# A change to a kernel

A Trainium2 kernel in raw Bass. Each change is traced through the code before it is run; then its result is given, and at the end why.

## The inputs

From the reference program:

~~~python
kernel_name = 'mk_xattn_ffn_d1_seqx_r2_847cc9'
~~~

The reference program's inputs, by name, type and shape:

~~~text
x: float32 [8, 512, 512]
ctx_1024: float32 [8, 512, 512]
mask_BxSxS2_bk1: bool [8, 512, 512]
L0_xattn_W_merge: float32 [512, 512]
L0_xattn_b_merge: float32 [512]
L0_ffn_clip_x: float32 [1]
L0_ffn_clip_down: float32 [1]
L0_ffn_w_gate: float32 [1408, 512]
L0_ffn_w_up: float32 [1408, 512]
L0_ffn_w_down: float32 [512, 1408]
~~~

## The kernel

This version passes the check below. Parts that the changes do not touch are left out, as marked.

~~~python
from contextlib import ExitStack
import concourse.bass as bass
from concourse import mybir
F32 = mybir.dt.float32
F32R = mybir.dt.float32r
F16 = mybir.dt.float16
BF16 = mybir.dt.bfloat16
U8 = mybir.dt.uint8
ALU = mybir.AluOpType
ACT = mybir.ActivationFunctionType
AX_X = mybir.AxisListType.X
ALL_MAX = bass.bass_isa.ReduceOp.max
P = 128
LOWEST = -3.0e38
MASKED = -1.0e30
ROUND = 12582912.0
QMAX = 127.0
EPS = 1e-5
def cross_attention_ffn(nc, x, context, mask, w_merge, b_merge, clip_x, clip_down,
                        w_gate, w_up, w_down, out):
    B, L, D = x.shape
    I = w_gate.shape[0]
    T = L // P
    NI = I // P
    SCALE = float(D) ** -0.5
    GR = I // B // 2
    DR = D // B
# ... lines 28 to 34 left out
    h_dram = nc.dram_tensor("h_dram", (B, P, NI * L), F32, kind="Internal").ap()
# ... lines 36 to 40 left out
    with ExitStack() as whole:
        def keep(name, shape, dt):
            return whole.enter_context(nc.sbuf_tensor(name, shape, dt))
# ... lines 44 to 47 left out
        gu_scale = keep("gu_scale", [P, 2, NI], F32)
        d_scale = keep("d_scale", [P, D], F32)
        ln2 = keep("ln2", [P, B, 5 * T], F32)
        clips = keep("clips", [P, 2], F32)
# ... lines 52 to 54 left out
        x_back = whole.enter_context(nc.semaphore("x_back"))
        x1_free = whole.enter_context(nc.semaphore("x1_free"))
        def attention():
            with ExitStack() as ctx:
                def sb(name, shape, dt):
                    return ctx.enter_context(nc.sbuf_tensor(name, shape, dt))
                def pb(name, shape, dt):
                    return ctx.enter_context(nc.psum_tensor(name, shape, dt))
                def sem(name):
                    return ctx.enter_context(nc.semaphore(name))
# ... lines 65 to 67 left out
                qT_hi, qT_lo = sb("qT_hi", [P, T, L], F32R), sb("qT_lo", [P, T, L], F32R)
                cT_hi, cT_lo = sb("cT_hi", [P, T, L], F32R), sb("cT_lo", [P, T, L], F32R)
# ... lines 70 to 98 left out
                mm = [pb(f"mm{i}", [P, 512], F32) for i in range(4)]
                tr = [pb(f"tr{i}", [P, 512], F32) for i in range(4)]
                x_in, mask_in, resid_in, w_in = sem("x_in"), sem("mask_in"), sem("resid_in"), sem("w_in")
# ... lines 102 to 105 left out
                t_done, t_hi, t_lo = sem("t_done"), sem("t_hi"), sem("t_lo")
                wm_done, wm_hid, wm_ready = sem("wm_done"), sem("wm_hid"), sem("wm_ready")
                s_done, masked, nmaxed, exped = sem("s_done"), sem("masked"), sem("nmaxed"), sem("exped")
# ... lines 109 to 120 left out
                clip_exp, clip_add, clip_rec, clip_made = (
                    sem("clip_exp"), sem("clip_add"), sem("clip_rec"), sem("clip_made"))
# ... lines 123 to 128 stand in the diff
                    with engine.Fori(0, (B - 1 - tail) // 2) as j:
                        step(2 * j + 1, 1)
# ... lines 131 to 133 left out
                def static(n, k):
                    return isinstance(n, int) and n == k
                def alone(engine):
                    engine.sem_inc(passed, 1)
                @block.sync
                def _(sp):
                    def load_x(n):
                        sp.dma_start(xq[:], x_t[n]).then_inc(x_in, 16)
# ... lines 142 to 151 left out
                    def first():
                        sp.sem_inc(x1_free, 16)
# ... lines 154 to 159 left out
                        sp.dma_start(clips[:, 0:1], clip_x.rearrange("(a d) -> a d", a=1).to_broadcast([P, 1])).then_inc(const_in, 16)
                        sp.dma_start(clips[:, 1:2], clip_down.rearrange("(a d) -> a d", a=1).to_broadcast([P, 1])).then_inc(const_in, 16)
# ... lines 162 to 168 left out
                    def step(n, p):
                        last = static(n, B - 1)
# ... lines 171 to 208 left out
                def _(gp):
# ... lines 210 to 235 left out
                    def step(n, p):
                        last = static(n, B - 1)
# ... lines 238 to 252 left out
                def _(act):
                    def transposed_hi(n, g):
                        act.wait_ge(t_done, 2 * T * n + g + 1)
                        if not static(n, 0) and g in (0, T):
                            act.wait_ge(s_done, T * n)
                        dst = cT_hi if g < T else qT_hi
                        nc.scalar.activation(dst[:, g % T, :], tr[g % 4][:], ACT.Copy).then_inc(t_hi, 1)
# ... lines 260 to 263 left out
                    def probs_hi(n, t):
                        act.wait_ge(rinved, T * n + t + 1)
                        if not static(n, 0) and t == 0:
                            act.wait_ge(g_done, T * n)
                        nc.scalar.activation(p_hi[:, t, :], probs[t % 3][:], ACT.Copy,
                                             scale=rinv[:, t:t + 1]).then_inc(p_hid, 1)
                    def mixed_hi(n, k):
# ... lines 271 to 273 left out
                        nc.scalar.activation(g_hi[:, k, :], mm[k][:], ACT.Copy).then_inc(g_hid, 1)
                    def merge_hi(k):
                        act.wait_ge(wm_done, k + 1)
                        nc.scalar.activation(wm_hi[:, k, :], tr[k][:], ACT.Copy).then_inc(wm_hid, 1)
                    def norm1(n, t):
                        if t == 0:
                            act.wait_ge(nmr1_made, n + 1)
                        nc.scalar.activation(xq[:, t, :], xq[:, t, :], ACT.Identity, bias=nmr1[:, t:t + 1],
# ... lines 282 to 287 left out
                    def weights_round(n, i):
                        if i == 0:
                            act.wait_ge(w_inved, n + 1)
                        part, rows = (wdn[0:DR, :], DR) if i == 4 else (wgu[0:GR, i, :], GR)
                        nc.scalar.activation(part, part, ACT.Identity, bias=rounder[0:rows, :],
                                             scale=w_inv[0:rows, i:i + 1]).then_inc(w_rounded, 1)
                    def weights_out(n, g):
                        act.wait_ge(w_done, 4 * n + g + 1)
                        if g < 2:
                            nc.scalar.activation(
                                gu_T[:, g, :, bass.ds(2 * GR * n, 2 * GR)].rearrange("p h (t r) -> p t h r", t=2),
                                tr[g][:].bitcast(F16)[:, 0:8 * GR].rearrange("p (t h r) -> p t h r", t=2, h=T),
                                ACT.Copy).then_inc(w_out, 1)
                        else:
                            a, b = ((0, DA), (DA, NI))[g - 2]
                            nc.scalar.activation(
                                wd_T[:, a:b, bass.ds(DR * n, DR)],
                                tr[g][:].bitcast(F16)[:, 0:(b - a) * DR].rearrange("p (i r) -> p i r", r=DR),
                                ACT.Copy).then_inc(w_out, 1)
                    def first():
                        act.wait_ge(consts, 6)
                        nc.scalar.activation(expc[:, 0:1], rounder[:], ACT.Identity).then_inc(warmed, 1)
                        for g in range(2 * T):
                            transposed_hi(0, g)
                    def step(n, p):
# ... lines 313 to 329 stand in the diff
                                norm1(n + 1, k)
                        if not start:
                            for i in range(4):
                                weights_round(n, i)
                        context_hi(n, p)
# ... lines 335 to 348 stand in the diff
                            act.wait_ge(warmed, 1)
                            nc.scalar.activation(expc[:], clips[:], ACT.Exp, scale=-1.0).then_inc(clip_exp, 1)
                    steps(act, first, step)
                    for g in range(4):
                        weights_out(B - 1, g)
                @block.vector
                def _(dve):
                    def transposed_lo(n, g):
                        dve.wait_ge(t_hi, 2 * T * n + g + 1)
                        hi, lo = (cT_hi, cT_lo) if g < T else (qT_hi, qT_lo)
                        nc.vector.tensor_tensor(lo[:, g % T, :], tr[g % 4][:], hi[:, g % T, :].bitcast(F32),
                                                ALU.subtract).then_inc(t_lo, 1)
                    def merge_lo(k):
                        dve.wait_ge(wm_hid, k + 1)
                        nc.vector.tensor_tensor(wm_lo[:, k, :], tr[k][:], wm_hi[:, k, :].bitcast(F32),
                                                ALU.subtract).then_inc(wm_ready, 1)
                    def row_stats1(n, a, b):
                        if a == 0:
                            dve.wait_ge(x_in, 16 * (n + 1))
                        for t in range(a, b):
                            nc.vector.bn_stats(st1[:, t, :], xq[:, t, :]).then_inc(stat1, 1)
                        if b < T:
                            return
                        dve.wait_ge(stat1, T * (n + 1))
                        alone(dve)
                        for t in range(T):
                            nc.vector.bn_aggr(mv1[:, t, :], st1[:, t, :]).then_inc(mean1, 1)
                        dve.wait_ge(mean1, T * (n + 1))
                        nc.vector.tensor_scalar_add(ve1[:], mv1[:, :, 1], EPS).then_inc(var1, 1)
                    def row_bias1(n):
# ... lines 379 to 381 left out
                        nc.vector.scalar_tensor_tensor(nmr1[:], mv1[:, :, 0], -1.0, rstd1[:], ALU.mult,
                                                       ALU.mult).then_inc(nmr1_made, 1)
                    def mask_and_max(n, t):
                        dve.wait_ge(s_done, T * n + t + 1)
# ... lines 386 to 390 left out
                        nc.vector.tensor_tensor_reduce(
                            out=probs[t % 3][:], in0=mm[t][:], in1=mneg[:, t, :], scale=1.0, scalar=LOWEST,
                            op0=ALU.add, op1=ALU.max, accum_out=rmax[:, t:t + 1]).then_inc(masked, 1)
                        dve.wait_ge(masked, T * n + t + 1)
                        nc.vector.tensor_scalar(nmax[:, t:t + 1], rmax[:, t:t + 1], -SCALE, None,
                                                ALU.mult).then_inc(nmaxed, 1)
                    def invert_sum(n, t):
                        dve.wait_ge(exped, T * n + t + 1)
                        nc.vector.reciprocal(rinv[:, t:t + 1], rsum[:, t:t + 1]).then_inc(rinved, 1)
                    def probs_lo(n, t):
                        dve.wait_ge(p_hid, T * n + t + 1)
                        nc.vector.scalar_tensor_tensor(p_lo[:, t, :], probs[t % 3][:], rinv[:, t:t + 1],
                                                       p_hi[:, t, :].bitcast(F32), ALU.mult,
                                                       ALU.subtract).then_inc(p_ready, 1)
                    def add_residual(m, k):
# ... lines 406 to 411 left out
                        nc.vector.tensor_tensor_reduce(
                            out=x1[:, k, :], in0=mm[k][:], in1=resid[:, k, :], scale=1.0, scalar=LOWEST,
                            op0=ALU.add, op1=ALU.max, accum_out=row2[:, 2 * T + k:2 * T + k + 1]).then_inc(x1_made, 1)
# ... lines 415 to 417 left out
                    def row_min2(m, k):
                        nc.vector.tensor_reduce(row2[:, 3 * T + k:3 * T + k + 1], x1[:, k, :], AX_X,
                                                ALU.min).then_inc(min2, 1)
                    def keep_rows2(m):
# ... lines 422 to 425 left out
                        dve.wait_ge(row2_made, T * (m + 1))
# ... lines 427 to 432 stand in the diff
                        dve.wait_ge(g_hid, T * n + k + 1)
                        nc.vector.tensor_tensor(g_lo[:, k, :], mm[k][:], g_hi[:, k, :].bitcast(F32),
                                                ALU.subtract).then_inc(g_ready, 1)
                    def weights_amax(n, part):
                        if part == 0:
                            dve.wait_ge(w_in, 48 * (n + 1))
                            if not static(n, 0):
                                alone(dve)
                            nc.vector.tensor_reduce(w_amax[0:GR, 0:4], wgu[0:GR, :, :], AX_X, ALU.max,
                                                    apply_absolute_value=True).then_inc(w_maxed, 1)
                        else:
                            nc.vector.tensor_reduce(w_amax[0:DR, 4:5], wdn[0:DR, :], AX_X, ALU.max,
                                                    apply_absolute_value=True).then_inc(w_maxed, 1)
                    def weights_scale(n):
                        dve.wait_ge(w_maxed, 2 * (n + 1))
                        if not static(n, 0):
                            dve.wait_ge(scale_stored, 48 * n)
                            dve.wait_ge(w_rounded, 5 * n)
                        nc.vector.tensor_scalar(w_scale[:], w_amax[:], 1.0 / QMAX, None, ALU.mult).then_inc(w_scaled, 1)
                        dve.wait_ge(w_scaled, n + 1)
                        nc.vector.reciprocal(w_inv[:], w_scale[:]).then_inc(w_inved, 1)
                    def weights16(n):
# ... lines 455 to 457 left out
                        nc.vector.tensor_scalar(wgu16[0:GR], wgu[0:GR], ROUND, None, ALU.subtract).then_inc(w16, 1)
                        dve.wait_ge(w_rounded, 5 * n + 5)
                        nc.vector.tensor_scalar(wdn16[0:DR], wdn[0:DR], ROUND, None, ALU.subtract).then_inc(w16, 1)
                    def clip_factors():
# ... lines 462 to 466 left out
                        nc.vector.tensor_scalar(sig127[:], sig127[:], 1.0 / QMAX, None, ALU.mult).then_inc(clip_made, 1)
                    def first():
                        dve.sem_inc(row2_free, 1)
                        dve.wait_ge(consts, 6)
                        row_stats1(0, 0, T)
                        row_bias1(0)
                        dve.wait_ge(nmr1_made, 1)
                        for t in range(T):
                            nc.vector.tensor_scalar(xq[:, t, :], xq[:, t, :], rstd1[:, t:t + 1], nmr1[:, t:t + 1],
                                                    ALU.mult, ALU.add).then_inc(q_ready, 1)
                        for g in range(2 * T):
                            transposed_lo(0, g)
                    def step(n, p):
                        last, start = static(n, B - 1), static(n, 0)
                        if not start:
# ... lines 482 to 508 stand in the diff
                            if not start:
                                add_residual(n - 1, k)
                                row_stats2(n - 1, k)
# ... lines 512 to 527 stand in the diff
                            clip_factors()
                    steps(dve, first, step)
                    weights16(B - 1)
# ... lines 531 to 537 stand in the diff
                    def transposes(n, p, g):
                        if g < T:
                            pe.wait_ge(c_in[p], 16 * ((n + 2 - p) // 2) if isinstance(n, int) else (n + 2 - p) * 8)
                            if static(n, 1):
                                pe.wait_ge(wm_ready, g + 1)
                            elif not static(n, 0):
                                pe.wait_ge(w_out, 4 * (n - 2) + g + 1)
                            src = cx[p]
                        else:
                            if g == T:
                                pe.wait_ge(q_ready, T * (n + 1))
                            src = xq
                        if static(n, 0):
                            if g >= 4:
                                pe.wait_ge(t_lo, g - 3)
                        else:
                            pe.wait_ge(t_lo, 2 * T * n + g - 3)
                        for t in range(T):
# ... lines 556 to 575 stand in the diff
                            pe.wait_ge(g_ready, T * (m + 1))
                        if not static(m, B - 1):
                            pe.wait_ge(masked, T * (m + 1) + k + 1)
                        product(mm[k], c_hi, c_lo, g_hi, g_lo, k, o_done)
                    def mixed(n, k):
# ... lines 581 to 586 left out
                        product(mm[k], p_hi, p_lo, wm_hi, wm_lo, k, g_done)
                    def weights(n, g):
# ... lines 589 to 592 left out
                        bank = tr[g][:].bitcast(F16)
                        if g < 2:
                            for t in range(2):
                                for h in range(T):
                                    at = (t * T + h) * GR
                                    last = nc.tensor.transpose(bank[:, at:at + GR],
                                                               wgu16[0:GR, 2 * g + t, h * P:(h + 1) * P],
                                                               ident16[0:GR, 0:GR])
                        else:
                            a, b = ((0, DA), (DA, NI))[g - 2]
                            for i in range(a, b):
                                last = nc.tensor.transpose(bank[:, (i - a) * DR:(i - a + 1) * DR],
                                                           wdn16[0:DR, i * P:(i + 1) * P], ident16[0:DR, 0:DR])
                        last.then_inc(w_done, 1)
                    def merge_transpose(k):
                        if k == 0:
                            pe.wait_ge(wm_in, 16)
                        for o in range(T):
                            last = nc.tensor.transpose(tr[k][:, o * P:(o + 1) * P],
                                                       x1[:, o, k * P:(k + 1) * P], ident[:])
                        last.then_inc(wm_done, 1)
# ... lines 614 to 617 left out
                    def step(n, p):
                        last, start = static(n, B - 1), static(n, 0)
# ... lines 620 to 626 left out
                        for k in range(T):
                            if not last:
                                transposes(n + 1, 1 - p, k)
                            if not start:
                                merged(n - 1, k)
# ... lines 632 to 638 stand in the diff
                                mixed(n, k)
                    steps(pe, first, step)
                    for k in range(T):
                        merged(B - 1, k)
                        weights(B - 1, k)
# ... lines 644 to 649 stand in the diff
            NP = len(PIECES)
            with ExitStack() as ctx:
                def sb(name, shape, dt):
                    return ctx.enter_context(nc.sbuf_tensor(name, shape, dt))
                def pb(name, shape, dt):
                    return ctx.enter_context(nc.psum_tensor(name, shape, dt))
                def sem(name):
                    return ctx.enter_context(nc.semaphore(name))
                hid = sb("hid", [P, SLOTS, NI * L], F32)
                xr = [xq, x1]
                y16 = sb("y16", [P, 2 * NI * L], F16)
                hq = [y16[:, i * NI * L:(i + 1) * NI * L].rearrange("p (i l) -> p i l", i=NI) for i in range(2)]
                xi = y16[:, 0:T * D].rearrange("p (t d) -> p t d", t=T)
                xT = [y16[:, (1 + i) * T * D:(2 + i) * T * D].rearrange("p (h l) -> p h l", h=T) for i in range(2)]
                silu = [y16[:, 3 * T * D + 2 * i * L:3 * T * D + 2 * (i + 1) * L].bitcast(F32) for i in range(3)]
                SILU_AT = [i % 2 for i in range(NI - 1)] + [(NI - 1) % 2 if NI % 2 == 0 else 2]
                y = sb("y", [P, T, D], F32)
                rounder = sb("rounder2", [P, 1], F32)
                far = sb("far", [P, B * T], F32)
# ... lines 669 to 680 stand in the diff
                yb = [*gu, *tp]
                x_in = [sem("fx_in0"), sem("fx_in1")]
                const_set, far_made = sem("const_set"), sem("far_made")
                top_made, top_all, scaled, inverted, q_set, mul_set = (
                    sem("top_made"), sem("top_all"), sem("scaled"), sem("inverted"), sem("q_set"), sem("mul_set"))
                affine, clipped, ints, turned, xT_out = (
                    sem("affine"), sem("clipped"), sem("ints"), sem("turned"), sem("xT_out"))
                gate_done, up_done, silu_done, hidden = (
                    sem("gate_done"), sem("up_done"), sem("silu_done"), sem("hidden"))
                hmaxed, hrun, slot_free, slot_full = sem("hmaxed"), sem("hrun"), sem("slot_free"), sem("slot_full")
                h_rounded, h_upper, h_int, down_done = (
                    sem("h_rounded"), sem("h_upper"), sem("h_int"), sem("down_done"))
                r_in, stored = [sem("r_in0"), sem("r_in1")], [sem("stored0"), sem("stored1")]
                y_scaled, y_added, last_added = sem("y_scaled"), sem("y_added"), sem("last_added")
                warmed = sem("f_warmed")
# ... lines 696 to 702 left out
                def static(n, k):
                    return isinstance(n, int) and n == k
# ... lines 705 to 713 stand in the diff
                    with engine.Fori(0, (B - 2 * peel) // 2) as j:
                        step(2 * j + peel, peel % 2)
                        step(2 * j + peel + 1, (peel + 1) % 2)
                    for n in range(B - peel, B):
                        step(n, n % 2)
# ... lines 719 to 744 stand in the diff
                        else:
# ... lines 746 to 753 stand in the diff
                    sp.wait_ge(stored[0], 16 * (B // 2))
                    sp.wait_ge(stored[1], 16 * (B // 2 - 1 + T))
# ... lines 756 to 766 stand in the diff
                                                    ALU.add).then_inc(y_added, 1)
                    for s in range(2):
                        step(s, s)
                    with gp.Fori(0, (B - 4) // 2) as j:
# ... lines 771 to 774 left out
                def _(act):
                    def layer_norm(b, p):
# ... lines 777 to 792 stand in the diff
                    def take_gate(b, i):
                        act.wait_ge(gate_done, NI * b + i + 1)
                        if not static(b, 0) or i >= 2:
                            act.wait_ge(hidden, NI * b + i - 1)
                        elif static(b, 0):
# ... lines 798 to 804 stand in the diff
                        last = static(b, B - 1)
                        for i in range(NI):
                            take_gate(b, i)
                            if i == 0 and not last:
                                layer_norm(b + 1, 1 - p)
                            if i == 8 and not last:
# ... lines 811 to 817 stand in the diff
                                                 scale=inv[:, 1:2]).then_inc(h_rounded, 1)
                    act.wait_ge(inverted, 2)
# ... lines 820 to 822 left out
                def _(dve):
                    def scale_of(i):
                        dve.wait_ge(top_all, i + 1)
                        nc.vector.tensor_tensor(scl[:, i:i + 1], top[:, i:i + 1], sig127[:, i:i + 1],
                                                ALU.mult).then_inc(scaled, 1)
                        dve.wait_ge(scaled, i + 1)
# ... lines 829 to 835 stand in the diff
                    dve.wait_ge(far_made, 4)
                    nc.vector.tensor_tensor(rows(far), rows(far), rstd, ALU.mult).then_inc(far_made, 1)
                    dve.wait_ge(far_made, 5)
                    nc.vector.tensor_reduce(tops[:, 0:1], far[:], AX_X, ALU.max).then_inc(top_made, 1)
                    scale_of(0)
                    dve.wait_ge(inverted, 1)
                    nc.vector.tensor_scalar(rows(q_mul), rstd, inv[:, 0:1], None, ALU.mult).then_inc(q_set, 1)
# ... lines 843 to 858 stand in the diff
                        dve.wait_ge(up_done, NI * b + i + 1)
                        if i == 0:
                            dve.wait_ge(slot_free, 16 * b + 16)
                        nc.vector.scalar_tensor_tensor(hid[:, b % SLOTS, i * L:(i + 1) * L], gu[2 * (i % 3) + 1][:],
                                                       gu_mul[:, 1, i:i + 1], silu[SILU_AT[i]], ALU.mult,
                                                       ALU.mult).then_inc(hidden, 1)
                    def largest_hidden(b, k):
                        lo, hi = MAXED[k]
                        dve.wait_ge(hidden, NI * b + hi)
# ... lines 868 to 881 stand in the diff
                        largest_hidden(b, NM - 1)
# ... lines 883 to 890 stand in the diff
                        for k, (a, b) in enumerate(PIECES):
                            dve.wait_ge(h_rounded, NP * s + k + 1)
                            if k == 0 and not (static(s, 0) or static(s, 1)):
                                dve.wait_ge(down_done, T * (s - 1))
                            nc.vector.tensor_scalar(hq[p][:, a:b, :].rearrange("p i l -> p (i l)"),
                                                    hid[:, slot2(s), a * L:b * L], ROUND, QMAX, ALU.subtract,
                                                    ALU.min).then_inc(h_upper, 1)
                            dve.wait_ge(h_upper, NP * s + k + 1)
                            nc.vector.tensor_scalar(hq[p][:, a:b, :], hq[p][:, a:b, :], -QMAX - 1.0, None,
                                                    ALU.max).then_inc(h_int, 1)
                    def scale_down(s, p):
                        for t in range(T):
                            dve.wait_ge(down_done, T * s + t + 1)
                            if static(s, 0):
                                dve.wait_ge(mul_set, 2)
                            else:
                                dve.wait_ge(y_added, T * (s - 1) + t + 1)
                            nc.vector.tensor_tensor(y[:, t, :], yb[T * p + t][:], d_mul[:], ALU.mult).then_inc(y_scaled, 1)
                    def down_step(s, p):
                        clip_hidden(s, p)
                        if not static(s, 0):
# ... lines 912 to 918 stand in the diff
                        nc.vector.tensor_tensor(y[:, t, :], yb[T * p + t][:], d_mul[:], ALU.mult).then_inc(y_scaled, 1)
                        dve.wait_ge(y_scaled, T * (B - 1) + t + 1)
                        nc.vector.tensor_tensor(xr[p][:, t, :], y[:, t, :], xr[p][:, t, :], ALU.add).then_inc(last_added, 1)
                @block.tensor
                def _(pe):
                    def turn(b, p):
                        for g in range(2):
                            if not static(b, 0):
                                pe.wait_ge(xT_out, 2 * (b - 1) + g + 1)
                            bank = tp[g][:].bitcast(F16)
                            for t in range(T):
                                if g == 0 and t % (T // 2) == 0:
                                    pe.wait_ge(ints, 2 * b + t // (T // 2) + 1)
                                for h in range(2):
                                    last = nc.tensor.transpose(bank[:, h * L + t * P:h * L + (t + 1) * P],
                                                               xi[:, t, (2 * g + h) * P:(2 * g + h + 1) * P],
                                                               ident16[:])
                            last.then_inc(turned, 1)
                    def gate_up(b, p, i):
                        if i == 0:
                            pe.wait_ge(xT_out, 2 * (b + 1))
                        before = i - 3 if i >= 3 else max(k for k in range(NI) if k % 3 == i) - NI
                        if before >= 0 or not static(b, 0):
                            pe.wait_ge(hidden, NI * b + before + 1)
                        for g, done in enumerate((gate_done, up_done)):
                            for h in range(T):
                                last = nc.tensor.matmul(gu[2 * (i % 3) + g][:], gu_T[:, g, h, i * P:(i + 1) * P],
                                                        xT[p][:, h, :], start=h == 0, stop=h == T - 1)
                            last.then_inc(done, 1)
# ... lines 948 to 954 left out
                    def down(s, p):
# ... lines 956 to 960 left out
                        for i, t in order:
# ... lines 962 to 969 left out
                            last = nc.tensor.matmul(yb[T * p + t][:], hq[p][:, i, t * P:(t + 1) * P],
# ... lines 971 to 997 left out
~~~

## The check

Each version is built for the chip and then run in the instruction-level simulator with its race detector on. The run must end, and the outputs must be finite and agree with the reference within bounds. A version can fail by a data race, a semaphore race, a deadlock, NaN or inf, wrong values, a read of memory that it has not written, or a refusal by the build. The simulator fills memory that was never written with NaN and refuses most reads of bytes that still belong to an earlier tile.

## Change 1, to the kernel above

~~~diff
--- before.py
+++ after.py
@@ -123,6 +123,7 @@
                 warmed = sem("warmed")
                 passed = sem("passed")
                 block = ctx.enter_context(nc.Block())
+                Q1_AFTER = ((), (0, 1), (2,), (3,))
                 def steps(engine, first, step, tail=1):
                     first()
                     step(0, 0)
@@ -313,17 +314,11 @@
                         last, start = static(n, B - 1), static(n, 0)
                         for t in range(T):
                             exps(n, t)
-                            if t:
-                                probs_hi(n, t - 1)
-                                if start:
-                                    merge_hi(t - 1)
-                                else:
-                                    weights_out(n - 1, t - 1)
-                        probs_hi(n, T - 1)
-                        if start:
-                            merge_hi(T - 1)
-                        else:
-                            weights_out(n - 1, T - 1)
+                            probs_hi(n, t)
+                            if start:
+                                merge_hi(t)
+                            else:
+                                weights_out(n - 1, t)
                         for k in range(T):
                             if not last:
                                 transposed_hi(n + 1, k)
@@ -335,14 +330,15 @@
                         for k in range(T):
                             if start:
                                 mixed_hi(n, k)
-                                transposed_hi(n + 1, T + k)
+                                for g in Q1_AFTER[k]:
+                                    transposed_hi(n + 1, T + g)
                             else:
                                 if not last:
                                     transposed_hi(n + 1, T + k)
                                 mixed_hi(n, k)
-                        if start:
-                            for i in range(4):
-                                weights_round(n, i)
+                            if start and k >= 2:
+                                weights_round(n, 2 * k - 4)
+                                weights_round(n, 2 * k - 3)
                         weights_round(n, 4)
                         if start:
                             act.wait_ge(const_in, 48)
@@ -427,6 +423,8 @@
                         dve.wait_ge(ve2_free, m + 1)
                         nc.vector.tensor_scalar_add(ve2[:], row2[:, 0:2 * T].rearrange("p (t two) -> p t two", two=2)[:, :, 1],
                                                     EPS).then_inc(var2, 1)
+                        if static(m, B - 1):
+                            row_min2(m, T - 1)
                         dve.wait_ge(min2, T * (m + 1))
                         nc.vector.tensor_copy(ln2[:, m, 0:4 * T], row2[:]).then_inc(row2_free, 1)
                     def mixed_lo(n, k):
@@ -482,27 +480,21 @@
                             weights16(n - 1)
                         for t in range(T):
                             mask_and_max(n, t)
-                            if t:
-                                invert_sum(n, t - 1)
-                            if t == 1 and not last:
-                                row_stats1(n + 1, 0, 2)
-                            if t == 2 and not last:
-                                row_stats1(n + 1, 2, T)
-                            if t == 3 and not start:
+                            if start:
+                                merge_lo(t)
+                            elif t < 2 and not last:
+                                row_stats1(n + 1, 2 * t, 2 * t + 2)
+                            elif t == 2:
                                 weights_amax(n, 0)
-                            if t:
-                                probs_lo(n, t - 1)
-                                if start:
-                                    merge_lo(t - 1)
-                        invert_sum(n, T - 1)
+                            invert_sum(n, t)
+                            probs_lo(n, t)
+                        if start:
+                            row_stats1(n + 1, 0, T)
                         if not last:
                             row_bias1(n + 1)
                         if not start:
                             weights_amax(n, 1)
                             weights_scale(n)
-                        probs_lo(n, T - 1)
-                        if start:
-                            merge_lo(T - 1)
                         for k in range(T):
                             if not last:
                                 transposed_lo(n + 1, k)
@@ -512,16 +504,17 @@
                         for k in range(T):
                             if start:
                                 mixed_lo(n, k)
-                                transposed_lo(n + 1, T + k)
+                                for g in Q1_AFTER[k]:
+                                    transposed_lo(n + 1, T + g)
+                                if k < 2:
+                                    weights_amax(n, k)
+                                if k == 1:
+                                    weights_scale(n)
                             else:
                                 if not last:
                                     transposed_lo(n + 1, T + k)
                                 mixed_lo(n, k)
                                 row_min2(n - 1, k)
-                        if start:
-                            weights_amax(n, 0)
-                            weights_amax(n, 1)
-                            weights_scale(n)
                         if not start:
                             keep_rows2(n - 1)
                         if start:
@@ -531,7 +524,8 @@
                     for k in range(T):
                         add_residual(B - 1, k)
                         row_stats2(B - 1, k)
-                        row_min2(B - 1, k)
+                        if k:
+                            row_min2(B - 1, k - 1)
                     keep_rows2(B - 1)
                 @block.tensor
                 def _(pe):
@@ -556,20 +550,22 @@
                             last = nc.tensor.transpose(tr[g % 4][:, t * P:(t + 1) * P],
                                                        src[:, t, (g % T) * P:(g % T + 1) * P], ident[:])
                         last.then_inc(t_done, 1)
-                    def product(bank, a_hi, a_lo, b_hi, b_lo, m, done):
+                    def product(bank, a_hi, a_lo, b_hi, b_lo, m, done, as_split=False):
                         cols = slice(m * P, (m + 1) * P)
                         for t in range(T):
+                            if as_split:
+                                pe.wait_ge(t_lo, T + t + 1)
                             nc.tensor.matmul(bank[:], a_hi[:, t, cols], b_hi[:, t, :], start=t == 0, stop=False)
                             nc.tensor.matmul(bank[:], a_hi[:, t, cols], b_lo[:, t, :], start=False, stop=False)
                             last = nc.tensor.matmul(bank[:], a_lo[:, t, cols], b_hi[:, t, :], start=False,
                                                     stop=t == T - 1)
                         last.then_inc(done, 1)
                     def scores(n, k):
-                        if k == 0:
+                        if k == 0 and not static(n, 0):
                             pe.wait_ge(t_lo, 2 * T * (n + 1))
                         if not static(n, 0):
                             pe.wait_ge(g_ready, T * (n - 1) + k + 1)
-                        product(mm[k], qT_hi, qT_lo, cT_hi, cT_lo, k, s_done)
+                        product(mm[k], qT_hi, qT_lo, cT_hi, cT_lo, k, s_done, as_split=static(n, 0) and k == 0)
                     def merged(m, k):
                         if k == 0:
                             pe.wait_ge(c_ready, m + 1)
@@ -632,7 +628,8 @@
                         for k in range(T):
                             if start:
                                 mixed(n, k)
-                                transposes(n + 1, 1 - p, T + k)
+                                for g in Q1_AFTER[k]:
+                                    transposes(n + 1, 1 - p, T + g)
                             else:
                                 if not last:
                                     transposes(n + 1, 1 - p, T + k)
@@ -644,6 +641,7 @@
         def ffn():
             SLOTS = 5
             SPILL = B - SLOTS
+            CUT = (NI + 1) // 2
             MAXED = ((0, 4), (4, 8), (8, NI - 1), (NI - 1, NI))
             NM = len(MAXED)
             PIECES = ((0, 1), (1, 3), (3, 6), (6, NI))
@@ -669,12 +667,13 @@
                 far2 = sb("far2", [P, B * T], F32)
                 q_mul = sb("q_mul", [P, B * T], F32)
                 q_add = sb("q_add", [P, B * T], F32)
-                tops = sb("tops", [P, 2], F32)
+                tops = sb("tops", [P, 1], F32)
                 top = sb("top", [P, 2], F32)
                 scl = sb("scl", [P, 2], F32)
                 inv = sb("inv", [P, 2], F32)
                 gu_mul = sb("gu_mul", [P, 2, NI], F32)
                 d_mul = sb("d_mul", [P, D], F32)
+                spare = sb("spare", [P, 1], F32)
                 hmax = sb("hmax", [P, NM + 1], F32)
                 gu = [pb(f"gu{i}", [P, 512], F32) for i in range(6)]
                 tp = [pb(f"tp{i}", [P, 512], F32) for i in range(2)]
@@ -705,9 +704,9 @@
                 def times(n, p, k=16):
                     return k * ((n - p) // 2 + 1) if isinstance(n, int) else (k // 2) * (n + 2 - p)
                 def batch2(s):
-                    return (s + SPILL) % B
+                    return B - 2 + s if s < 2 else s + SPILL - 2 if s < SLOTS else s - SLOTS
                 def slot2(s):
-                    return (s + SPILL) % SLOTS
+                    return (s + B - 2) % SLOTS
                 def steps(engine, step, peel):
                     for n in range(peel):
                         step(n, n % 2)
@@ -719,26 +718,27 @@
                 @block.sync
                 def _(sp):
                     sp.sem_inc(slot_free, 16 * SLOTS)
-                    sp.sem_inc(slot_full, 16 * SLOTS)
+                    sp.sem_inc(slot_full, 32 * SLOTS)
                     def load(b, p, done):
                         sp.dma_start(xr[p][:], x1_dram[b].rearrange("p (t d) -> p t d", t=T)).then_inc(done[p], 16)
                     sp.wait_ge(x1_free, 16 * (B + 1))
                     load(1, 1, x_in)
                     for b in range(SPILL):
                         for n in (2 * b, 2 * b + 1):
-                            sp.wait_ge(ints, 2 * (n + 1))
+                            sp.wait_ge(affine, T * (n + 1))
                             load(n + 2, n % 2, x_in)
                         sp.wait_ge(hrun, b + 1)
                         sp.dma_start(h_dram[b], hid[:, b, :]).then_inc(slot_free, 16)
                         sp.wait_ge(slot_free, 16 * (SLOTS + b + 1))
-                    for s in range(2):
-                        sp.wait_ge(ints, 2 * (B - 1 + s))
-                        load(batch2(s), s, r_in)
+                    def reload(b, half):
+                        sp.wait_ge(slot_full, 32 * (SLOTS + b) + 16 * half)
+                        sp.wait_ge(h_upper, NP * (b + 1))
+                        cols = slice(half * CUT * L, (CUT + half * (NI - CUT)) * L)
+                        sp.dma_start(hid[:, slot2(SLOTS + b), cols], h_dram[b][:, cols]).then_inc(slot_full, 16)
                     for s in range(B):
                         p = s % 2
-                        if s < SPILL:
-                            sp.wait_ge(h_upper, NP * (s + 1))
-                            sp.dma_start(hid[:, slot2(SLOTS + s), :], h_dram[s]).then_inc(slot_full, 16)
+                        if s == 0:
+                            reload(0, 0)
                         if s < B - 1:
                             sp.wait_ge(y_added, T * (s + 1))
                             sp.dma_start(out_t[batch2(s)], xr[p][:]).then_inc(stored[p], 16)
@@ -746,8 +746,8 @@
                             for t in range(T):
                                 sp.wait_ge(last_added, t + 1)
                                 sp.dma_start(out_t[batch2(s)][:, t, :], xr[p][:, t, :]).then_inc(stored[p], 16)
-                        if s < SPILL:
-                            sp.wait_ge(slot_full, 16 * (SLOTS + s + 1))
+                        if s < 2 * SPILL - 1:
+                            reload((s + 1) // 2, (s + 1) % 2)
                         if s + 2 < B:
                             sp.wait_ge(stored[p], times(s, p))
                             load(batch2(s + 2), p, r_in)
@@ -756,11 +756,13 @@
                 @block.gpsimd
                 def _(gp):
                     nc.gpsimd.memset(rounder[:], ROUND).then_inc(const_set, 1)
-                    for i in range(2):
-                        gp.wait_ge(top_made, i + 1)
-                        nc.gpsimd.partition_all_reduce(top[:, i:i + 1], tops[:, i:i + 1], P, ALL_MAX).then_inc(top_all, 1)
+                    gp.wait_ge(top_made, 1)
+                    nc.gpsimd.partition_all_reduce(top[:, 0:1], tops[:], P, ALL_MAX).then_inc(top_all, 1)
+                    gp.wait_ge(hrun, B)
+                    nc.gpsimd.partition_all_reduce(top[:, 1:2], hmax[:, NM:NM + 1], P, ALL_MAX).then_inc(top_all, 1)
                     def step(s, p):
-                        gp.wait_ge(r_in[p], times(s, p))
+                        if not (static(s, 0) or static(s, 1)):
+                            gp.wait_ge(r_in[p], times(s, p) - 16)
                         for t in range(T):
                             gp.wait_ge(y_scaled, T * s + t + 1)
                             nc.gpsimd.tensor_tensor(xr[p][:, t, :], y[:, t, :], xr[p][:, t, :],
@@ -777,16 +779,15 @@
                         if static(b, 0):
                             act.wait_ge(x_back, 16)
                             act.wait_ge(q_set, 2)
-                        elif p == 0:
-                            act.wait_ge(x_in[0], times(b, 0) - 16)
                         else:
-                            act.wait_ge(x_in[1], times(b, 1))
-                        for t in range(T):
-                            nc.scalar.activation(xr[p][:, t, :], xr[p][:, t, :], ACT.Identity,
+                            act.wait_ge(x_in[p], times(b, p) - 16 * (1 - p))
+                            act.wait_ge(ints, 2 * b)
+                        for t in range(1 if static(b, 0) else T):
+                            nc.scalar.activation(y[:, t, :], xr[p][:, t, :], ACT.Identity,
                                                  bias=q_add[:, bass.ds(T * b + t, 1)],
                                                  scale=q_mul[:, bass.ds(T * b + t, 1)]).then_inc(affine, 1)
                     def take_xT(b, p):
-                        for g in range(2):
+                        for g in range(1 if static(b, 0) else 2):
                             act.wait_ge(turned, 2 * b + g + 1)
                             nc.scalar.activation(xT[p][:, 2 * g:2 * g + 2, :].rearrange("p h l -> p (h l)"),
                                                  tp[g][:].bitcast(F16), ACT.Copy).then_inc(xT_out, 1)
@@ -798,7 +799,7 @@
                             act.wait_ge(mul_set, 1)
                         nc.scalar.activation(silu[SILU_AT[i]], gu[2 * (i % 3)][:], ACT.Silu,
                                              scale=gu_mul[:, 0, i:i + 1]).then_inc(silu_done, 1)
-                    nc.scalar.activation(hmax[:, 0:1], clips[:, 0:1], ACT.Silu).then_inc(warmed, 1)
+                    nc.scalar.activation(spare[:], clips[:, 0:1], ACT.Silu).then_inc(warmed, 1)
                     layer_norm(0, 0)
                     take_xT(0, 0)
                     def step(b, p):
@@ -811,7 +812,7 @@
                                 take_xT(b + 1, 1 - p)
                     steps(act, step, 1)
                     def round_hidden(s, p):
-                        act.wait_ge(slot_full, 16 * s + 16)
+                        act.wait_ge(slot_full, 32 * s + 32)
                         for a, b in PIECES:
                             part = hid[:, slot2(s), a * L:b * L]
                             nc.scalar.activation(part, part, ACT.Identity, bias=rounder[:, 0:1],
@@ -829,7 +830,6 @@
                         nc.vector.reciprocal(inv[:, i:i + 1], scl[:, i:i + 1]).then_inc(inverted, 1)
                     nc.vector.tensor_tensor(rows(far), largest, mean, ALU.subtract).then_inc(far_made, 1)
                     nc.vector.tensor_tensor(rows(far2), mean, least, ALU.subtract).then_inc(far_made, 1)
-                    dve.wait_ge(warmed, 1)
                     nc.vector.memset(hmax[:], 0.0).then_inc(far_made, 1)
                     dve.wait_ge(far_made, 3)
                     nc.vector.tensor_tensor(far[:], far[:], far2[:], ALU.max).then_inc(far_made, 1)
@@ -843,16 +843,16 @@
                     dve.wait_ge(q_set, 1)
                     nc.vector.scalar_tensor_tensor(rows(q_add), mean, -1.0, rows(q_mul), ALU.mult,
                                                    ALU.mult).then_inc(q_set, 1)
-                    nc.vector.tensor_scalar(gu_mul[:], gu_scale[:], scl[:, 0:1], None, ALU.mult).then_inc(mul_set, 1)
-                    def quantise(b, p, half):
+                    dve.wait_ge(q_set, 2)
+                    def quantise(b, half):
                         part = slice(half * T // 2, (half + 1) * T // 2)
-                        dve.wait_ge(affine, T * b + (half + 1) * T // 2)
-                        nc.vector.tensor_scalar(xr[p][:, part, :], xr[p][:, part, :], QMAX, -QMAX - 1.0, ALU.min,
+                        dve.wait_ge(affine, T if static(b, 0) else T * b + (half + 1) * T // 2)
+                        nc.vector.tensor_scalar(y[:, part, :], y[:, part, :], QMAX, -QMAX - 1.0, ALU.min,
                                                 ALU.max).then_inc(clipped, 1)
                         dve.wait_ge(clipped, 2 * b + half + 1)
                         if not static(b, 0):
                             dve.wait_ge(turned, 2 * b)
-                        nc.vector.tensor_scalar(xi[:, part, :], xr[p][:, part, :], ROUND, ROUND, ALU.add,
+                        nc.vector.tensor_scalar(xi[:, part, :], y[:, part, :], ROUND, ROUND, ALU.add,
                                                 ALU.subtract).then_inc(ints, 1)
                     def make_hidden(b, i):
                         dve.wait_ge(silu_done, NI * b + i + 1)
@@ -868,14 +868,22 @@
                         dve.sem_inc(passed, 1)
                         nc.vector.tensor_reduce(hmax[:, k:k + 1], hid[:, b % SLOTS, lo * L:hi * L], AX_X,
                                                 ALU.max, apply_absolute_value=True).then_inc(hmaxed, 1)
-                    quantise(0, 0, 0)
-                    quantise(0, 0, 1)
+                    dve.wait_ge(x_back, 16)
+                    for t in range(1, T):
+                        nc.vector.tensor_scalar(y[:, t, :], xr[0][:, t, :], q_mul[:, t:t + 1], q_add[:, t:t + 1],
+                                                ALU.mult, ALU.add).then_inc(affine, 1)
+                    quantise(0, 0)
+                    quantise(0, 1)
+                    nc.vector.tensor_scalar(gu_mul[:], gu_scale[:], scl[:, 0:1], None, ALU.mult).then_inc(mul_set, 1)
+                    dve.wait_ge(turned, 2)
+                    nc.vector.tensor_copy(xT[0][:, 2:4, :].rearrange("p h l -> p (h l)"),
+                                          tp[1][:].bitcast(F16)).then_inc(xT_out, 1)
                     def step(b, p):
                         last = static(b, B - 1)
                         for i in range(NI):
                             make_hidden(b, i)
                             if i in (2, 3) and not last:
-                                quantise(b + 1, 1 - p, i - 2)
+                                quantise(b + 1, i - 2)
                             for k, (_, hi) in enumerate(MAXED[:-1]):
                                 if i == hi:
                                     largest_hidden(b, k)
@@ -883,8 +891,6 @@
                         dve.wait_ge(hmaxed, NM * (b + 1))
                         nc.vector.tensor_reduce(hmax[:, NM:NM + 1], hmax[:], AX_X, ALU.max).then_inc(hrun, 1)
                     steps(dve, step, 1)
-                    dve.wait_ge(hrun, B)
-                    nc.vector.tensor_copy(tops[:, 1:2], hmax[:, NM:NM + 1]).then_inc(top_made, 1)
                     scale_of(1)
                     nc.vector.tensor_scalar(d_mul[:], d_scale[:], scl[:, 1:2], None, ALU.mult).then_inc(mul_set, 1)
                     def clip_hidden(s, p):
@@ -912,7 +918,7 @@
                             scale_down(s - 1, 1 - p)
                     steps(dve, down_step, 2)
                     p = (B - 1) % 2
-                    dve.wait_ge(r_in[p], 16 * (B // 2))
+                    dve.wait_ge(r_in[p], 16 * (B // 2 - 1))
                     for t in range(T):
                         dve.wait_ge(down_done, T * (B - 1) + t + 1)
                         dve.wait_ge(y_added, T * (B - 2) + t + 1)
~~~

### Trace

1. Hunks in order.
- `Q1_AFTER` is a new tuple giving which query transposes of batch 1 follow `mixed(0, k)`.
- ACT attention step: per trip, `exps`, `probs_hi`, then `merge_hi` or `weights_out`, all at index t with no lag. Semaphores include `rinved`, `p_hid`, `wm_done`, `wm_hid`, `w_out`.
- ACT mixed loop: `Q1_AFTER` order, and `weights_round` pairs at k = 2, 3.
- DVE `keep_rows2`: a last `row_min2` for batch B-1.
- DVE attention step: `mask_and_max`, then `merge_lo` / `row_stats1` / `weights_amax`, then `invert_sum`, `probs_lo`, all at index t.
- DVE mixed loop: `Q1_AFTER`, with amax and scale moved. DVE tail: `row_min2` lagged.
- PE: `product` gains per-tile `t_lo` waits for `scores(0, 0)`, and the mixed loop follows `Q1_AFTER`.
- FFN: `CUT`, `tops` at [P, 1], `spare`; new `batch2` and `slot2`; `slot_full` counted in 32s with half reloads.
- FFN: the normalised x goes to `y` instead of `xr`; batch 0 is split between ACT and DVE; the second all-reduce reads `hmax`; `r_in` counts drop by one load; the `warmed` wait is removed.

2. ACT order in step 0. `steps` runs `first()` and then `step(0, 0)`, so `start` is true. ACT issues `exps(0,0)`, `probs_hi(0,0)`, `merge_hi(0)`, `exps(0,1)` and so on. `probs_hi` opens with `act.wait_ge(rinved, T * n + t + 1)`, which is rinved >= 1 for t = 0. `merge_hi(0)` follows it and holds the increment `.then_inc(wm_hid, 1)`.

3. DVE order in step 0. With `start` true, DVE issues `mask_and_max(0,0)`, `merge_lo(0)`, `invert_sum(0,0)`, `probs_lo(0,0)`. `merge_lo(0)` opens with `dve.wait_ge(wm_hid, k + 1)`, which is wm_hid >= 1. `rinved` is raised in `invert_sum` by `nc.vector.reciprocal(rinv[:, t:t + 1], rsum[:, t:t + 1]).then_inc(rinved, 1)`, which DVE reaches only after `merge_lo(0)`.

4. Do these two waits close a cycle?
- `mask_and_max(0,0)` raises `masked` and `nmaxed` to 1, and `exps(0,0)` can then run.
- ACT stops at rinved >= 1 with rinved at 0.
- DVE stops at wm_hid >= 1 with wm_hid at 0.
- ACT's next increment of `wm_hid` lies behind its wait, and DVE's first increment of `rinved` lies behind its own.
- The Trainium skill's PSUM page gives the ScalarE and VectorE queues as strict FIFO, so neither engine passes its blocked wait.

5. Could another instruction supply either count? ACT's `first()` prints only the warm-up activation and `transposed_hi(0, g)`. DVE's `first()` prints statistics, normalisation and `transposed_lo`. PE raises `wm_done` in `merge_transpose`, not `wm_hid`. If some unprinted line raised `wm_hid` early, the old `merge_lo(k)` wait for k + 1 would no longer mean that `wm_hi[:, k]` was written. The printed increments are the only plausible sources.

6. Comparison with the old order at the same spot. There DVE ran `mask_and_max(0)`, `mask_and_max(1)`, `invert_sum(0)`, `row_stats1(1, 0, 2)`, `probs_lo(0)`, `merge_lo(0)`. ACT ran `exps(0)`, `exps(1)`, `probs_hi(0)`, `merge_hi(0)`. There `invert_sum(0)` preceded `merge_lo(0)`, so rinved reached 1 before DVE asked for `wm_hid`. The new text places `merge_lo(t)` before `invert_sum(n, t)` while ACT keeps `probs_hi` before `merge_hi`. The cycle is certain at t = 0.

7. Later steps of attention (n >= 1). ACT runs `weights_out(n - 1, t)` after `probs_hi`, and DVE has no `merge_lo` there. The cycle belongs to step 0 alone, which is reached first.

8. Split scores, `pe.wait_ge(t_lo, T + t + 1)`: `transposed_lo(0, g)` raises `t_lo` in order g = 0..7. At count T + t + 1 all of cT and qT tile t are done, and the last tile waits for 8. This part is sound.

9. FFN order, with B = 2 + 2·SPILL from the load loop, so B = 8 and SPILL = 3. `batch2` gives 6, 7, 3, 4, 5, 0, 1, 2 and `slot2` gives 1, 2, 3, 4, 0, 1, 2, 3. Slots after the first phase hold 5, 6, 7, 3, 4, so s = 0..4 match. Reloads of 0, 1, 2 enter slots 1, 2, 3 after `h_upper` of steps 0, 1, 2. `slot_full` starts at 160; halves lift it to 176 and 192, and `round_hidden(5)` waits for 192.

10. Could `xT_out` be a semaphore race, since ACT and DVE each add one for batch 0? `turn(1)` asks for 1, which either could meet. Yet its `ints` wait of 3 needs `quantise(1, 0)`, which follows `make_hidden(0, 2)`, which needs `gate_up(0)` on PE. That already waited for `xT_out` 2, so PE had to be past it in program order.

11. `y` as scratch: `layer_norm(b)` waits `act.wait_ge(ints, 2 * b)`, so batch b-1 has been read. `xr` keeps batches 6 and 7, which s = 0, 1 use as residuals. `r_in[0]` then counts 16 for s = 2, matching `times(s, p) - 16`. For the last DVE wait, `r_in[1]` gets loads for s = 3, 5, 7, giving 48 = 16·(4 - 1).

12. `hmax`: the warm-up now writes `spare`, so the removed `warmed` wait guarded nothing else. GpSimd reads column NM after hrun >= B, and DVE writes it no more.

13. Weighing. The FFN changes checked hold together. The ACT and DVE order in step 0 of attention forms a two-engine wait cycle independent of timing: `merge_lo(0)` needs `merge_hi(0)`, which sits behind `probs_hi(0,0)`, which needs `invert_sum(0,0)`, which sits behind `merge_lo(0)`. The forecast is a deadlock in the first batch, before any output is stored.

Verdict before the run: it deadlocks (chance of passing: 2 in 100).

### Result

The version deadlocked.

~~~text
DeadlockException: Deadlock detected!
simulate(): machine quiescent with 21 timeline(s) still parked — deadlock:
  core 0 I-1579: parked on SemWait { wait: SyncWait { sync_type: semaphore, id: 118, ant_name: Some("wm_ready"), wait_mode: sem_ge_imm, wait_value: Some(1), wait_reg: None }, receive_overhead_ns: 12 }
  core 0 I-289: parked on SemWait { wait: SyncWait { sync_type: semaphore, id: 139, ant_name: Some("var1"), wait_mode: sem_ge_imm, wait_value: Some(2), wait_reg: None }, receive_overhead_ns: 35 }
  core 0 I-409: parked on SemWait { wait: SyncWait { sync_type: semaphore, id: 123, ant_name: Some("rinved"), wait_mode: sem_ge_imm, wait_value: Some(1), wait_reg: None }, receive_overhead_ns: 8 }
[cut]
~~~

## Trying a fix

Steps 3 and 4 found it. The ACT line is I-409, in `probs_hi(0, 0)` at `rinved` 1. PE's I-1579 waits for `wm_ready` 1, behind `merge_lo(0)`; I-289 at `var1` 2 follows too. DVE must call `invert_sum` before `merge_lo`, as ACT's order requires.

~~~diff
--- before.py
+++ after.py
@@ -481,12 +481,12 @@
                         for t in range(T):
                             mask_and_max(n, t)
-                            if start:
-                                merge_lo(t)
-                            elif t < 2 and not last:
+                            if not start and t < 2 and not last:
                                 row_stats1(n + 1, 2 * t, 2 * t + 2)
-                            elif t == 2:
+                            elif not start and t == 2:
                                 weights_amax(n, 0)
                             invert_sum(n, t)
                             probs_lo(n, t)
+                            if start:
+                                merge_lo(t)
                         if start:
                             row_stats1(n + 1, 0, T)
~~~

DVE now raises `rinved` before it asks for `wm_hid`, so ACT passes `probs_hi(0, t)` and `merge_hi(t)` in turn, and each trip closes before the next. No count or buffer changes, and later batches keep their order. The remaining risk is a second fault that the deadlock hid, most likely in the FFN, where ACT and DVE both raise `xT_out` and `affine` for batch 0. Chance of passing: 80 in 100.

The patched version passed the check.

The run confirms that batch 0 no longer closes the wait cycle, and nothing hidden behind it failed; the patched version was not run on a chip. This cures the fault. It gives up `merge_lo(t)` as DVE's work between `mask_and_max(0, t)` and `invert_sum(0, t)`. Moving `merge_hi(t)` before `probs_hi(0, t)` on ACT could keep that, untested. Tying I-289 to DVE's stop rests on a left-out wait for `var1`.

## Why change 1 failed

The rule comes from the code: in batch 0 DVE must raise `rinved` before it waits for `wm_hid`, as long as ACT waits for `rinved` ahead of `merge_hi(t)`. Before the change, `invert_sum(n, t - 1)` and `probs_lo(n, t - 1)` ran ahead of `merge_lo(t - 1)`.

A chip would hang too (not run): the PSUM page of the Trainium skill gives ScalarE and VectorE queues as strict FIFO, and the debugging page names unsatisfiable semaphore waits as a cause of hangs.

The trace in hindsight. The forecast was right, and steps 2 to 4 decided it. Step 9's B = 8 and SPILL = 3 follow from B = 2 + 2·SPILL and `SPILL = B - SLOTS`; step 11's 48 is three loads of 16.

Step 5 excluded another source of `wm_hid` partly by plausibility, since parts of the kernel are left out (both `first()` bodies are printed whole); the parks on `rinved` and `wm_ready` show that nothing freed ACT and that `merge_lo(0)` never completed. The failing run never reached the FFN. The patched version keeps the lines of steps 8 to 12 and passed, so it supports those steps in the simulator only.

To carry over. When a change reorders a loop in which two in-order engines wait for each other, for example by removing a one-trip lag, write both engines' waits and increments side by side for each branch that the trips take and check that each signal is issued before its engine waits for the reply.
